# Edge-weight scaling of the weighted pass (pass 2) moved from the Vector engine to the Scalar engine

A Trainium2 kernel in raw Bass, reviewed for correctness before it was run.

## The reference

~~~python
import numpy as np
import jax
import jax.numpy as jnp
def _softmax(x, axis=-1):
    return jax.nn.softmax(x, axis=axis)
def _gelu(x):
    return jax.nn.gelu(x, approximate=True)
def _silu(x):
    return jax.nn.silu(x)
def _sigmoid(x):
    return jax.nn.sigmoid(x)
def _layernorm(x, axis=-1, eps=1e-05):
    m = jnp.mean(x, axis=axis, keepdims=True)
    v = jnp.var(x, axis=axis, keepdims=True)
    return (x - m) / jnp.sqrt(v + eps)
def _scatter_add(tgt, idx, src, axis=0):
    return tgt.at[idx].add(src)
def _segment_sum(src, seg, n):
    return jax.ops.segment_sum(src, seg, n)
kernel_name = 'mk_gnn_preln_d4_gnn_r8_3bf275'
def setup_inputs(seed: int=0):
    np.random.seed(seed)
    _w = jnp.asarray
    def _rec_inputs():
        import jax
        import jax.numpy as jnp
        _gk = jax.random.key(seed)
        x = -0.0005121 + 1.001 * jax.random.normal(jax.random.fold_in(_gk, 1), (6250, 64), jnp.float32)
        src = jax.random.randint(jax.random.fold_in(_gk, 2), (200000,), 0, 6250, jnp.int32)
        dst = jax.random.randint(jax.random.fold_in(_gk, 3), (200000,), 0, 6250, jnp.int32)
        _o = jnp.argsort(dst, stable=True)
        src = src[_o]
        dst = dst[_o]
        edge_type_8 = jax.random.randint(jax.random.fold_in(_gk, 13), (200000,), 0, 8, jnp.int32)
        edge_weight = jax.random.uniform(jax.random.fold_in(_gk, 14), (200000,), jnp.float32, 0.0, 1)
        return (x, src, dst, edge_type_8, edge_weight)
    x, src, dst, edge_type_8, edge_weight = _rec_inputs()
    def _L0_gnn_setup():
        import jax, jax.numpy as jnp
        import numpy as np
        N_NODES = 6250
        key = jax.random.key(seed)
        k = jax.random.split(key, 7)
        N, E, D = (N_NODES, 100000, 64)
        x = jax.random.normal(k[0], (N, D), dtype=jnp.float32)
        edge_src = jax.random.randint(k[1], (E,), 0, N, dtype=jnp.int32)
        edge_dst = jax.random.randint(k[2], (E,), 0, N, dtype=jnp.int32)
        s1 = 1.0 / np.sqrt(D)
        w1 = jax.random.uniform(k[3], (D, D), jnp.float32, -s1, s1)
        b1 = jax.random.uniform(k[4], (D,), jnp.float32, -s1, s1)
        w2 = jax.random.uniform(k[5], (D, D), jnp.float32, -s1, s1)
        b2 = jax.random.uniform(k[6], (D,), jnp.float32, -s1, s1)
        return {'x': x, 'edge_src': edge_src, 'edge_dst': edge_dst, 'w1': w1, 'b1': b1, 'w2': w2, 'b2': b2}
    _L0_gnn_all = _L0_gnn_setup()
    _L0_gnn_in = {k: v for k, v in _L0_gnn_all.items() if k in ('w1', 'b1', 'w2', 'b2')}
    del _L0_gnn_all
    def _L1_gnn_setup():
        import jax, jax.numpy as jnp
        import numpy as np
        N_NODES = 12500
        N_EDGES = 200000
        IN_CH = 64
        OUT_CH = 64
        key = jax.random.key(seed)
        k1, k2, k3, k4 = jax.random.split(key, 4)
        x = jax.random.normal(k1, (N_NODES, IN_CH), dtype=jnp.float32)
        edge_index = jax.random.randint(k2, (2, N_EDGES), 0, N_NODES, dtype=jnp.int64)
        W1 = jax.random.normal(k3, (2 * IN_CH, OUT_CH), dtype=jnp.float32) * (1.0 / np.sqrt(2 * IN_CH))
        b1 = jnp.zeros((OUT_CH,), dtype=jnp.float32)
        W2 = jax.random.normal(k4, (OUT_CH, OUT_CH), dtype=jnp.float32) * (1.0 / np.sqrt(OUT_CH))
        b2 = jnp.zeros((OUT_CH,), dtype=jnp.float32)
        return {'x': x, 'edge_index': edge_index, 'W1': W1, 'b1': b1, 'W2': W2, 'b2': b2}
    _L1_gnn_all = _L1_gnn_setup()
    _L1_gnn_in = {k: v for k, v in _L1_gnn_all.items() if k in ('W1', 'b1', 'W2', 'b2')}
    del _L1_gnn_all
    def _L2_gnn_setup():
        import jax, jax.numpy as jnp
        import numpy as np
        N_NODES = 6250
        N_EDGES = 100000
        D_IN = 64
        D_OUT = 64
        key = jax.random.key(seed)
        ks = jax.random.split(key, 8)
        feat = jax.random.normal(ks[0], (N_NODES, D_IN), dtype=jnp.float32)
        weight = jax.random.uniform(ks[1], (N_EDGES,), dtype=jnp.float32)
        W_self = jax.random.normal(ks[2], (D_OUT, D_IN), dtype=jnp.float32) * 0.1
        b_self = jax.random.normal(ks[3], (D_OUT,), dtype=jnp.float32) * 0.1
        W_neigh = jax.random.normal(ks[4], (D_OUT, D_IN), dtype=jnp.float32) * 0.1
        b_neigh = jax.random.normal(ks[5], (D_OUT,), dtype=jnp.float32) * 0.1
        src = jax.random.randint(ks[6], (N_EDGES,), 0, N_NODES, dtype=jnp.int64)
        dst = jax.random.randint(ks[7], (N_EDGES,), 0, N_NODES, dtype=jnp.int64)
        return {'feat': feat, 'weight': weight, 'W_self': W_self, 'b_self': b_self, 'W_neigh': W_neigh, 'b_neigh': b_neigh, 'src': src, 'dst': dst}
    _L2_gnn_all = _L2_gnn_setup()
    _L2_gnn_in = {k: v for k, v in _L2_gnn_all.items() if k in ('W_self', 'b_self', 'W_neigh', 'b_neigh')}
    del _L2_gnn_all
    def _L3_gnn_setup():
        import jax, jax.numpy as jnp
        import numpy as np
        N_NODES = 6250
        N_EDGES = 100000
        D_IN, D_HID, D_OUT = (64, 64, 64)
        N_REL, N_BASES = (8, 4)
        def _per_edge_inv_deg(dst, edge_type, n_nodes, n_rel):
            deg = jnp.zeros((n_rel, n_nodes), jnp.float32).at[edge_type, dst].add(1.0)
            return 1.0 / jnp.maximum(deg[edge_type, dst], 1.0)
        def _rgcn_conv(x, src, dst, edge_type, inv_deg, basis, comp, root, bias):
            n_nodes = x.shape[0]
            xs = x[src]
            c = comp[edge_type]
            m = c[:, 0:1] * (xs @ basis[0])
            for b in range(1, basis.shape[0]):
                m = m + c[:, b:b + 1] * (xs @ basis[b])
            agg = jax.ops.segment_sum(m * inv_deg[:, None], dst, num_segments=n_nodes)
            return agg + x @ root + bias
        key = jax.random.key(seed)
        ks = jax.random.split(key, 12)
        x = jax.random.normal(ks[0], (N_NODES, D_IN), dtype=jnp.float32)
        src = jax.random.randint(ks[1], (N_EDGES,), 0, N_NODES)
        dst = jax.random.randint(ks[2], (N_EDGES,), 0, N_NODES)
        edge_index = jnp.stack([src, dst]).astype(jnp.int64)
        edge_type = jax.random.randint(ks[3], (N_EDGES,), 0, N_REL).astype(jnp.int64)
        s = 0.1
        return {'x': x, 'edge_index': edge_index, 'edge_type': edge_type, 'basis1': jax.random.normal(ks[4], (N_BASES, D_IN, D_HID), jnp.float32) * s, 'comp1': jax.random.normal(ks[5], (N_REL, N_BASES), jnp.float32) * s, 'root1': jax.random.normal(ks[6], (D_IN, D_HID), jnp.float32) * s, 'bias1': jnp.zeros((D_HID,), jnp.float32), 'basis2': jax.random.normal(ks[7], (N_BASES, D_HID, D_OUT), jnp.float32) * s, 'comp2': jax.random.normal(ks[8], (N_REL, N_BASES), jnp.float32) * s, 'root2': jax.random.normal(ks[9], (D_HID, D_OUT), jnp.float32) * s, 'bias2': jnp.zeros((D_OUT,), jnp.float32)}
    _L3_gnn_all = _L3_gnn_setup()
    _L3_gnn_in = {k: v for k, v in _L3_gnn_all.items() if k in ('basis1', 'comp1', 'root1', 'bias1', 'basis2', 'comp2', 'root2', 'bias2')}
    del _L3_gnn_all
    return {'x': x, 'src': src, 'dst': dst, 'edge_type_8': edge_type_8, 'edge_weight': edge_weight, 'L0_gnn_w1': _L0_gnn_in['w1'], 'L0_gnn_b1': _L0_gnn_in['b1'], 'L0_gnn_w2': _L0_gnn_in['w2'], 'L0_gnn_b2': _L0_gnn_in['b2'], 'L1_gnn_W1': _L1_gnn_in['W1'], 'L1_gnn_b1': _L1_gnn_in['b1'], 'L1_gnn_W2': _L1_gnn_in['W2'], 'L1_gnn_b2': _L1_gnn_in['b2'], 'L2_gnn_W_self': _L2_gnn_in['W_self'], 'L2_gnn_b_self': _L2_gnn_in['b_self'], 'L2_gnn_W_neigh': _L2_gnn_in['W_neigh'], 'L2_gnn_b_neigh': _L2_gnn_in['b_neigh'], 'L3_gnn_basis1': _L3_gnn_in['basis1'], 'L3_gnn_comp1': _L3_gnn_in['comp1'], 'L3_gnn_root1': _L3_gnn_in['root1'], 'L3_gnn_bias1': _L3_gnn_in['bias1'], 'L3_gnn_basis2': _L3_gnn_in['basis2'], 'L3_gnn_comp2': _L3_gnn_in['comp2'], 'L3_gnn_root2': _L3_gnn_in['root2'], 'L3_gnn_bias2': _L3_gnn_in['bias2']}
def reference(x, src, dst, edge_type_8, edge_weight, L0_gnn_w1, L0_gnn_b1, L0_gnn_w2, L0_gnn_b2, L1_gnn_W1, L1_gnn_b1, L1_gnn_W2, L1_gnn_b2, L2_gnn_W_self, L2_gnn_b_self, L2_gnn_W_neigh, L2_gnn_b_neigh, L3_gnn_basis1, L3_gnn_comp1, L3_gnn_root1, L3_gnn_bias1, L3_gnn_basis2, L3_gnn_comp2, L3_gnn_root2, L3_gnn_bias2):
    import jax
    import jax.numpy as jnp
    def _L0_gnn_ref(x, edge_src, edge_dst, w1, b1, w2, b2):
        import jax, jax.numpy as jnp
        import numpy as np
        N_NODES = 6250
        N = N_NODES
        ones = jnp.ones(edge_src.shape[0], dtype=jnp.float32)
        out_deg = jax.ops.segment_sum(ones, edge_src, num_segments=N)
        in_deg = jax.ops.segment_sum(ones, edge_dst, num_segments=N)
        prod = out_deg[edge_src] * in_deg[edge_dst]
        prod = jnp.where(prod == 0, 1.0, prod)
        norm = jax.lax.rsqrt(prod)
        msg = x[edge_src] * norm[:, None]
        agg = jax.ops.segment_sum(msg, edge_dst, num_segments=N)
        h = jnp.einsum('nd,dh->nh', agg, w1) + b1
        h = jax.nn.gelu(h, approximate=False)
        out = jnp.einsum('nh,hd->nd', h, w2) + b2
        return out
    def _L1_gnn_ref(x, edge_index, W1, b1, W2, b2):
        import jax, jax.numpy as jnp
        import numpy as np
        N_NODES = 12500
        N_EDGES = 200000
        IN_CH = 64
        OUT_CH = 64
        src = edge_index[0]
        dst = edge_index[1]
        xi = x[dst]
        xj = x[src]
        h = jnp.concatenate([xi, xj - xi], axis=-1)
        h = jax.nn.relu(h @ W1 + b1)
        h = jax.nn.relu(h @ W2 + b2)
        out = jax.ops.segment_max(h, dst, num_segments=x.shape[0])
        return jnp.where(jnp.isfinite(out), out, jnp.zeros_like(out))
    def _L2_gnn_ref(feat, weight, W_self, b_self, W_neigh, b_neigh, src, dst):
        import jax, jax.numpy as jnp
        import numpy as np
        N_NODES = 6250
        N_EDGES = 100000
        D_IN = 64
        D_OUT = 64
        n = feat.shape[0]
        msg = feat[src] * weight[:, None]
        neigh_sum = jax.ops.segment_sum(msg, dst, num_segments=n)
        deg = jax.ops.segment_sum(jnp.ones_like(weight), dst, num_segments=n)
        h_neigh = neigh_sum / jnp.maximum(deg, 1.0)[:, None]
        rst = feat @ W_self.T + b_self + (h_neigh @ W_neigh.T + b_neigh)
        return rst
    def _L3_gnn_ref(x, edge_index, edge_type, basis1, comp1, root1, bias1, basis2, comp2, root2, bias2):
        import jax, jax.numpy as jnp
        import numpy as np
        N_NODES = 6250
        N_EDGES = 100000
        D_IN, D_HID, D_OUT = (64, 64, 64)
        N_REL, N_BASES = (8, 4)
        def _per_edge_inv_deg(dst, edge_type, n_nodes, n_rel):
            deg = jnp.zeros((n_rel, n_nodes), jnp.float32).at[edge_type, dst].add(1.0)
            return 1.0 / jnp.maximum(deg[edge_type, dst], 1.0)
        def _rgcn_conv(x, src, dst, edge_type, inv_deg, basis, comp, root, bias):
            n_nodes = x.shape[0]
            xs = x[src]
            c = comp[edge_type]
            m = c[:, 0:1] * (xs @ basis[0])
            for b in range(1, basis.shape[0]):
                m = m + c[:, b:b + 1] * (xs @ basis[b])
            agg = jax.ops.segment_sum(m * inv_deg[:, None], dst, num_segments=n_nodes)
            return agg + x @ root + bias
        src, dst = (edge_index[0], edge_index[1])
        inv_deg = _per_edge_inv_deg(dst, edge_type, x.shape[0], comp1.shape[0])
        h = _rgcn_conv(x, src, dst, edge_type, inv_deg, basis1, comp1, root1, bias1)
        h = jax.nn.relu(h)
        return _rgcn_conv(h, src, dst, edge_type, inv_deg, basis2, comp2, root2, bias2)
    edge_index = jnp.stack([src, dst])
    h = jnp.maximum(_layernorm(x, axis=-1), 0.0)
    x = x + _L0_gnn_ref(h, src, dst, L0_gnn_w1, L0_gnn_b1, L0_gnn_w2, L0_gnn_b2)
    h = jnp.maximum(_layernorm(x, axis=-1), 0.0)
    x = x + _L1_gnn_ref(h, edge_index, L1_gnn_W1, L1_gnn_b1, L1_gnn_W2, L1_gnn_b2)
    h = jnp.maximum(_layernorm(x, axis=-1), 0.0)
    x = x + _L2_gnn_ref(h, edge_weight, L2_gnn_W_self, L2_gnn_b_self, L2_gnn_W_neigh, L2_gnn_b_neigh, src, dst)
    h = jnp.maximum(_layernorm(x, axis=-1), 0.0)
    x = x + _L3_gnn_ref(h, edge_index, edge_type_8, L3_gnn_basis1, L3_gnn_comp1, L3_gnn_root1, L3_gnn_bias1, L3_gnn_basis2, L3_gnn_comp2, L3_gnn_root2, L3_gnn_bias2)
    return x
_drawn_inputs = setup_inputs
def setup_inputs(seed=0):
    import zlib
    import numpy as np
    out = dict(_drawn_inputs(seed))
    spreads = {'L1_gnn_b1': (0.0, 0.1),
     'L1_gnn_b2': (0.0, 0.1),
     'L3_gnn_bias1': (0.0, 0.1),
     'L3_gnn_bias2': (0.0, 0.1)}
    factors = {'L0_gnn_b1': 2.982}
    for name, (base, spread) in spreads.items():
        noise = np.random.default_rng([zlib.crc32(name.encode()), seed]).standard_normal(out[name].shape)
        drawn = base * np.exp(spread * noise) if base else spread * noise
        out[name] = jnp.asarray(drawn.astype(out[name].dtype))
    for name, factor in factors.items():
        out[name] = (out[name] * factor).astype(out[name].dtype)
    return out
~~~

## The kernel before

This version passed the check below.

Parts that the change does not touch are left out, as marked.

~~~python
import concourse.bass as bass
from concourse import mybir
from contextlib import ExitStack
N = 6250
E = 200000
D = 64
T = 8
NB = 4
P = 128
J = 50
NPAD = P * J
ST = 2
GH = 2
G = ST * GH
SH = P * GH
SC = ST * SH
K = 8
KD = 4
NI = -(-E // (SC * K))
NS = NI * K
EP = NS * SC
EH = EP // ST
NCH = NS * G
AW = D + T
JG = 10
NG = J // JG
HB = 16
HQ = 2
NHB = NCH // HB
PEEL = 2
EPS = 1e-5
ROUND = 1.5 * 2.0 ** 23
CH = 128
NC = EP // CH
CP = 112
CK = NC // CP
WN = 2
NGRP = -(-(NC + NPAD // WN) // P)
TP = NGRP * P
BS = P // WN
NF = 4
CW = (J + T) * WN
SLOTS = TP * WN
JB = 5
JA = J // JB
BY_PRODUCT = {1: (1, 4, 6), 2: (0, 1, 2, 4, 5, 6), 3: (), 4: ()}
MIDROW = (EH - SH * 2) * ST + (P - 1) * 2 * G + G + GH - 1
def gnn_kernel(nc, x, src, dst, typ, wgt, dst_row, prev_row, typ_row,
               gcn_w1, gcn_b1, gcn_w2, gcn_b2,
               edge_w1, edge_b1, edge_w2, edge_b2,
               self_wT, self_b, neigh_wT, neigh_b,
               basis1, comp1, root1, bias1, basis2, comp2, root2, bias2, out):
    f32, f16, bf16, i32 = mybir.dt.float32, mybir.dt.float16, mybir.dt.bfloat16, mybir.dt.int32
    ALU = mybir.AluOpType
    ACT = mybir.ActivationFunctionType
    AX = mybir.AxisListType
    tab = nc.dram_tensor("node_table", [NPAD, D], f32).ap()
    ytab = nc.dram_tensor("typed_table", [NPAD * T, D], f32).ap()
    spread = nc.dram_tensor("spread_table", [EP + NPAD, AW], f32).ap()
    scans = nc.dram_tensor("scan_rows", [EP, D], f32).ap()
    flags_d = nc.dram_tensor("keep_and_type_rows", [2, EP], bf16).ap()
    ctab = nc.dram_tensor("chunk_table", [NC, NF * CH], f32).ap()
    keep_d = nc.dram_tensor("step_keeps", [NGRP, P], bf16).ap()
    group_d = nc.dram_tensor("node_group_rows", [NS, P], f16).ap()
    sums_d = nc.dram_tensor("slot_sums", [NPAD + SLOTS, AW], f32).ap()
    with ExitStack() as ctx:
        def sb(name, shape, dt=f32):
            return ctx.enter_context(nc.sbuf_tensor(name, shape, dt))
        def sem(name):
            return ctx.enter_context(nc.semaphore(name))
        src_i = sb("src_i", [P, NCH + K * G], i32)
        srct_i = sb("srct_i", [P, NCH + K * G], i32)
        wgt_inv = sb("wgt_inv", [P, 2 * NCH])
        wgt_s, inv_s = wgt_inv[:, 0:NCH], wgt_inv[:, NCH:2 * NCH]
        keep0 = wgt_inv[:, 0:TP // 2].bitcast(bf16)
        hi_s = sb("hi_s", [P, NCH], f16)
        lo_s = sb("lo_s", [P, NCH], f16)
        xs = sb("xs", [P, J, D])
        hs = sb("hs", [P, J, D])
        ws = sb("ws", [P, J, D])
        big = sb("big", [P, 2 * J * D + J * AW])
        es, rs = (big[:, n * J * D:n * J * D + J * D].rearrange("p (j d) -> p j d", d=D) for n in range(2))
        ax = big[:, 2 * J * D:].rearrange("p (j d) -> p j d", d=AW)
        cnt = sb("cnt", [P, J, T])
        odeg = sb("odeg", [P, J])
        deg = sb("deg", [P, J])
        dmask = sb("dmask", [P, J])
        gcnf = sb("gcnf", [P, J])
        meanf = sb("meanf", [P, J])
        csum = sb("csum", [P, J])
        pre = sb("pre", [P, 1])
        st = [sb(f"st{n}", [P, J]) for n in range(3)]
        end_i = sb("end_i", [P, J], i32)
        start_i = sb("start_i", [P, J], i32)
        def part(t, n, w=NCH):
            return t[:, :, :].rearrange("p j d -> p (j d)")[:, n * w:n * w + w]
# ... lines 97 to 118 left out
        typc = sb("typc", [P, 1])
        pair = sb("pair", [P, ST])
        ones = sb("ones", [P, J])
        bd = {n: sb(f"bd_{n}", [P, P]) for n in ("g1", "g2", "ea", "eb", "sf", "ng", "r1", "r2", "w2")}
# ... lines 123 to 130 left out
        idx = sb("idx", [P, K, G], i32)
        gat = sb("gat", [P, K, GH, ST, D])
        flags = sb("flags", [P, 2, KD, SH], bf16)
        keep = flags[:, 0, :, :]
        typb = flags[:, 1, :, :]
        keep8 = flags[:, :, :, :].rearrange("p r k n -> p (r k) n")
        dmp = sb("dmp", [P, KD, ST, GH, D])
        scn = sb("scn", [P, 2, SH])
        group_t = scn[:, :, :].rearrange("p b n -> p (b n)")[0:NS // 4, 0:2 * P].bitcast(f16)
# ... lines 140 to 163 left out
        slt = sb("slot_scans", [AW, 2, P])
        chk = gat[:, 0:2, :, :, :].rearrange("p k g t d -> p (k g t d)")
        cst = gat[:, :, :, :, :].rearrange("p (b x) g t d -> p b (x g t d)", b=2)
        srw = dmp[:, 0:2, :, :, :].rearrange("p k t g d -> p k (t g d)")[:, :, 0:AW]
        cuts = [KD * G * AW] + [2 * G * D] * 2 + [2 * SH] * 5
        shared = sb("shared", [P, max(sum(cuts), 2 * 5 * T * D)])
        at = [sum(cuts[:n]) for n in range(len(cuts))]
        axe = shared[:, 0:cuts[0]].rearrange("p (k t g d) -> p k t g d", k=KD, t=ST, g=GH)
        axf, axl = (shared[:, a:a + c].rearrange("p (b g t d) -> p b g t d", b=2, g=GH, t=ST)
                    for a, c in zip(at[1:3], cuts[1:3]))
        fil, fit, tpr, hsm, zed = (shared[:, a:a + c].rearrange("p (b n) -> p b n", b=2)
# ... lines 175 to 182 left out
        ps = ctx.enter_context(nc.psum_tensor("ps", [P, 8 * 512], f32))
# ... lines 184 to 240 left out
        s_chosen = sem("nodes_of_groups_chosen")
        s_pick = sem("rows_picked")
        s_tabrdy = sem("table_values_ready")
        s_tab = sem("table_written")
# ... lines 245 to 250 left out
        s_idx = sem("index_slots_filled")
        s_gat = [sem(f"rows_gathered{k}") for k in range(K)]
        s_scl = sem("rows_scaled")
        s_turn = sem("rows_transposed")
        s_scan = sem("superchunks_scanned")
# ... lines 256 to 289 left out
        MLP = 1
        PADDED = [s for s in range(NS - K, NS) if EH + s * SH >= E]
        NPASS = 5
        idx_tab = [src_i, src_i, src_i, srct_i, srct_i]
        wgt_tab = [None, None, wgt_s, inv_s, inv_s]
        IDXF = NS + K
        def nth(q):
            return q - 1
        ORDER_T, ORDER_M = [], []
# ... lines 299 to 316 left out
        BY_VECTOR = [key for key in ORDER_T if key[0] != "g2"]
        PLAIN = [key for key in ORDER_M if key[0] not in ("y0", "y1")]
# ... lines 319 to 330 left out
        def since(eng, semaphore, value):
            if not isinstance(value, int) or value > 0:
                eng.wait_ge(semaphore, value)
        def steps(eng, count, per, body, lag=0, tail=0):
# ... lines 335 to 362 left out
        def dense(eng, body, trail):
            def unit(g):
                body(g, lambda m: not isinstance(g, int) or g >= m, lambda m: not isinstance(g, int) or g + m < NGRP)
            for g in range(2):
                unit(g)
# ... lines 368 to 374 left out
        def by_dma(q, n):
            return G - (n in BY_PRODUCT[q]), (GH - (n in BY_PRODUCT[q])) * (NS - K + n in PADDED)
        def gathered(q, s, c, n):
            done = sum(NI * by_dma(o, n)[0] - by_dma(o, n)[1] for o in range(1, q))
            per, left_out = by_dma(q, n)
            return 16 * (done + (c + 1) * per - left_out * is_at(s, NS - K + n))
        def products_until(q, c, n):
            done = NI * sum(len(BY_PRODUCT[o]) for o in range(1, q))
            return done + c * len(BY_PRODUCT[q]) + sum(m < n for m in BY_PRODUCT[q])
        def place(s, c, n, ahead):
            c1, n1 = c + (n + ahead) // K, (n + ahead) % K
            return s + ahead, c1, n1, not isinstance(s, int) or s + ahead < NS
        def product_bank(q, n):
            return bank(7 if q == MLP else 6 + n % 2, JB * D)
        def picked_until(q, c, n):
            if q == MLP:
                return products_until(q, c, n)
            return products_until(q, c, n - 1) if n else products_until(q, c, 0) - (K - 1 in BY_PRODUCT[q])
        def product_loads(q):
            return NI * sum(len(BY_PRODUCT[o]) > 0 for o in range(1, q))
        zero_rows = EP + NPAD
        zero_per = zrow // AW * P
# ... lines 397 to 400 left out
        def _(sp):
# ... lines 402 to 413 left out
            sp.wait_ge(s_flag, 1)
            for n, row in enumerate((keep_r, typ_r)):
                sp.dma_start(flags_d[n, :].rearrange("(p m) -> p m", p=P), row).then_inc(s_rowd, 16)
            sp.wait_ge(s_kpd, 16)
            sp.dma_start(keep0[0:AW, :], keep_d.rearrange("g u -> (g u)")[None, :].to_broadcast([AW, TP])).then_inc(s_kpl, 16)
            sp.wait_ge(s_zs, 1)
            for n, (w, b) in {"g1": (gcn_w1, gcn_b1), "g2": (gcn_w2, gcn_b2),
# ... lines 421 to 424 left out
                sp.dma_start(bd[n][D:P, D:P], w).then_inc(s_w, 16)
                if b is not None:
                    sp.dma_start(bias[n][:, :], b[None, :].to_broadcast([P, D])).then_inc(s_w, 16)
            for h in range(ST):
                sp.dma_start(eb2[D * h:D * h + D, :], edge_b2[:, None]).then_inc(s_w, 16)
            for n, (ba, co) in enumerate(((basis1, comp1), (basis2, comp2))):
# ... lines 431 to 441 left out
            sp.dma_start(ax, sums_d[0:NPAD, :].rearrange("(p j) d -> p j d", j=J)).then_inc(s_ax, 16)
            sp.dma_start(wgt_s, wgt).then_inc(s_wgt, 16)
            def table(q, rows):
                for g in range(NG):
# ... lines 446 to 454 left out
            def load_flags(s, h, n_rows, w):
                slots = keep8[:, KD * h:KD * h + KD, :] if n_rows == 1 else flags[:, :, 2 * h:2 * h + 2, :]
                for n in range(ST):
                    row = flags_d[0:n_rows, bass.ds(n * EH + s * SH, w * SH)][None, :, :].to_broadcast([D, n_rows, w * SH])
                    if n_rows == 1:
                        to = slots[D * n:D * n + D, :, :].rearrange("d k n -> d (k n)").unsqueeze(1)
                    else:
                        to = slots[D * n:D * n + D, :, :, :].rearrange("d r k n -> d r (k n)")
                    sp.dma_start(to, row).then_inc(s_keep[h], 16)
            def load_spread(s, h):
                sp.dma_start(axe[:, 2 * h:2 * h + 2, :, :, :].rearrange("p k t g d -> p (k t g d)"),
                             spread[bass.ds(s * SC, 2 * SC), :].rearrange("(p r) d -> p (r d)", p=P)
                             ).then_inc(s_axe[h], 16)
            def load_groups(c, h):
                rows = group_d[bass.ds(c * K + h * KD, KD), :].rearrange("k e -> (k e)")[None, :].to_broadcast([P, KD * P])
                sp.dma_start(grows[:, KD * h:KD * h + KD, :].rearrange("p k e -> p (k e)"), rows).then_inc(s_grl[h], 16)
            def edge_pass(q):
                if BY_PRODUCT[q]:
                    sp.wait_ge(s_grd, 16)
                    since(sp, s_msk, products_until(q, 0, 0))
                    for h in range(2):
                        load_groups(0, h)
# ... lines 477 to 484 left out
                def within(s):
                    return not isinstance(s, int) or s < NS
                def step(s, c, n, live):
                    if q != MLP and n % KD == 0 and live(KD) and within(s + KD):
# ... lines 489 to 493 left out
                    if q == MLP and n % 2 and within(s - 1 + KD):
                        sp.wait_ge(s_scan, nth(q) * NS + s + 1)
                        load_flags(s - 1 + KD, n // 2 % 2, 2, 2)
                    if BY_PRODUCT[q] and n % KD == KD - 1 and (not isinstance(c, int) or c + 1 < NI):
                        since(sp, s_msk, products_until(q, c, n + 1))
                        load_groups(c + 1, n // KD)
                eights(sp, step, 0, 1)
# ... lines 501 to 519 left out
        def _(pool):
# ... lines 521 to 547 left out
            nc.gpsimd.iota(typc[:, :], [[0, 1]], base=T - D, channel_multiplier=1, **loose)
            for n in range(ST):
                last = nc.gpsimd.memset(crow[n][:, :], 0.0)
            last.then_inc(s_const, 1)
# ... lines 552 to 570 left out
            def gather_chunks(x):
                nc.gpsimd.indirect_dma_start(chk[:, :], None, ctab[:, :],
                                             bass.IndirectOffsetOnAxis(ap=chunk_i[:, x:x + 1], axis=0)).then_inc(s_chk, 16)
            def scatter_slots(b):
                pool.wait_ge(s_srw, b + 1)
                nc.gpsimd.indirect_dma_start(sums_d[:, :], bass.IndirectOffsetOnAxis(ap=slot_i[:, b // 2, b % 2:b % 2 + 1], axis=0),
                                             srw[:, b % 2, :], None).then_inc(s_slot[b % 2], 16)
            pool.wait_ge(s_tbl, 1)
            for b in range(2):
                pool.wait_ge(s_ctd[b], 16 * 2 * ST)
            gather_chunks(0)
            for x in range(1, NGRP):
# ... lines 583 to 589 left out
            def edge_pass(q):
# ... lines 591 to 596 left out
                def step(s, c, k, live):
# ... lines 598 to 600 left out
                    for g in range(G):
                        if any(is_at(s, unit) for unit in PADDED) and g % ST == ST - 1:
                            continue
                        if k in BY_PRODUCT[q] and g == G - 1:
                            continue
                        nc.gpsimd.indirect_dma_start(gat[:, k, g // ST, g % ST, :], None, table[:, :],
                                                     bass.IndirectOffsetOnAxis(ap=idx[:, k, g:g + 1], axis=0)
                                                     ).then_inc(s_gat[k], 16)
                eights(pool, step, tail=1)
                for h in range(KD // 2):
# ... lines 611 to 613 left out
                for j in range(J):
                    nc.gpsimd.indirect_dma_start(es[:, j, :], None, scans[:, :],
                                                 bass.IndirectOffsetOnAxis(ap=end_i[:, j:j + 1], axis=0)
                                                 ).then_inc(s_ends[j // JG], 16)
            pool.wait_ge(s_zero, 16 * zero_parts)
            for j in range(J):
                if j % JG == 0:
                    pool.wait_ge(s_sprd, j // JG + 1)
                nc.gpsimd.indirect_dma_start(spread[:, :], bass.IndirectOffsetOnAxis(ap=start_i[:, j:j + 1], axis=0),
                                             ax[:, j, :], None).then_inc(s_scat, 16)
            for q in range(1, NPASS):
                edge_pass(q)
        @block.scalar
        def _(act):
            roots = [0]
            def root(c=slice(0, J)):
                roots[0] += 1
                act.wait_ge(s_sq, roots[0])
                nc.scalar.activation(st[1][:, c], st[0][:, c], ACT.Sqrt).then_inc(s_rt, 1)
            def keep_transposed(name, g):
                c = ORDER_T.index((name, g))
                act.wait_ge(s_lt, c + 1)
                since(act, s_lm, features_used(c))
                nc.scalar.copy(tsl[:, c % 2, :], wide(c % 2)).then_inc(s_lc, 1)
            def typed(m, g, some=range(JG)):
                for j in range(g * JG + some[0], g * JG + some[-1] + 1):
                    act.wait_ge(s_ym, m * J + j + 1)
                    y = j // 5
                    since(act, s_yd[y % 2], 16 * (m * NG + y // 2))
                    nc.scalar.copy(ysl[:, y % 2, j % 5, :], bank(4 + j % 2)).then_inc(s_ya, 1)
            def group(g):
                return slice(g * JG, g * JG + JG)
            def edge_pass(q):
                lag = 3 if q == MLP else 1
                def step(s, c, n, live):
                    b, k = n % 2, n % KD
                    if q == MLP and live(0):
                        act.wait_ge(s_axe[k // 2], 16 * (c * 2 + n // KD + 1))
                        since(act, s_turn, nth(q) * NS + s - 1)
                        for to, first in ((axf, 0), (axl, T)):
                            last = nc.scalar.copy(to[:, b, :, :, :].rearrange("p g t d -> p t g d"),
                                                  axe[:, k, :, :, first:first + D])
                        last.then_inc(s_axc, 1)
                    if q == MLP and live(2):
                        act.wait_ge(s_mlp, s - 1)
                        act.wait_ge(s_wsum, s - 1)
                        since(act, s_scan, nth(q) * NS + s - 3)
                        nc.scalar.activation(zed[:, b, :], bank(6, SH), ACT.Relu,
                                             bias=eb2[:, 0:1]).then_inc(s_zed, 1)
                        nc.scalar.copy(inv_s[:, bass.ds((s - 2) * G, G)], bank(6)[:, SH:SH + G]).then_inc(s_wev, 1)
                    if q == MLP and live(1):
                        act.wait_ge(s_hsum, s)
                        nc.scalar.activation(hsm[:, 1 - b, :], hsm[:, 1 - b, :], ACT.Relu).then_inc(s_relu, 1)
                    if live(lag):
                        c1, n1 = lagged(c, n, lag)
                        k1 = n1 % KD
                        act.wait_ge(s_back, nth(q) * NS + s - lag + 1)
                        since(act, s_dump[k1 // 2], 16 * (nth(q) * NI * 2 + c1 * 2 + n1 // KD))
                        nc.scalar.copy(dmp[:, k1, :, :, :],
                                       bank(2 + k1 % 2, G * D).rearrange("p (g t d) -> p t g d", g=GH, t=ST)
                                       ).then_inc(s_evac, 1)
                        if k1 % 2:
                            act.wait_ge(s_evac, nth(q) * NS + s - lag + 1)
                            act.dma_start(scans[bass.ds((s - lag - 1) * SC, 2 * SC), :].rearrange("(p r) d -> p (r d)", p=P),
                                          dmp[:, k1 - 1:k1 + 1, :, :, :].rearrange("p k t g d -> p (k t g d)")
                                          ).then_inc(s_dump[k1 // 2], 16)
                eights(act, step, lag)
            root()
            for n in range(4 * ST):
                for g in range(GH):
                    m = GH * n + g
                    act.wait_ge(s_ctt, m + 1)
                    since(act, s_ctd[n % 2], 16 * (n // 2))
                    nc.scalar.copy(cst[0:NS // 4, n % 2, :].rearrange("s (u f g e) -> s u f g e", u=2, f=NF, g=GH)[:, :, :, g, :],
                                   bank(4 + m % 4)[0:NS // 4, :].rearrange("s (f u e) -> s u f e", u=2, f=NF)
                                   ).then_inc(s_cte, 1)
                act.wait_ge(s_cte, GH * n + GH)
                rows = ctab[(n // 4 * NS + n % 4 * (NS // 4)) * 2:(n // 4 * NS + (n % 4 + 1) * (NS // 4)) * 2, :]
                act.dma_start(rows.rearrange("(s u) n -> s (u n)", u=2), cst[0:NS // 4, n % 2, :]).then_inc(s_ctd[n % 2], 16)
            act.wait_ge(s_grt, 1)
            nc.scalar.copy(group_t, bank(1)[0:NS // 4, :]).then_inc(s_grk, 1)
            act.wait_ge(s_grk, 1)
            act.dma_start(group_d.rearrange("(a s) p -> s a p", a=4), group_t.rearrange("s (a p) -> s a p", a=4)).then_inc(s_grd, 16)
            root()
            act.wait_ge(s_rowd, 32)
            def keep_keys(g, h, live):
                act.wait_ge(s_kt, g + 1)
                if live:
                    act.wait_ge(s_soh, 8 * g + 4 * h - 4)
                nc.scalar.copy(keys[:, :, h * BS:h * BS + BS],
                               bank(6, 3 * P).rearrange("p (f u) -> p f u", f=3)[:, :, h * BS:h * BS + BS]).then_inc(s_key, 1)
            def keep_slot_rows(b, h, live):
                act.wait_ge(s_bbk, b + 1)
                if live is not None:
                    act.wait_ge(s_slot[h], 16 * live)
                nc.scalar.copy(srw[:, h, :], bank(7, AW)).then_inc(s_srw, 1)
            keep_keys(0, 0, False)
            def group_of_steps(g, live, more):
                for n in range(8):
                    h = n // 4
                    for r in range(4):
                        act.wait_ge(s_stb, 32 * g + 4 * n + r + 1)
                        if n % 4 == 0 and r == 0 and live(1):
                            act.wait_ge(s_blk, 2 * g + h - 1)
# ... lines 718 to 774 left out
        def _(dve):
# ... lines 776 to 891 left out
            def count_sources(s, i, k, live):
                b = k % 2
                since(dve, s_hist, s - 1)
                onehots(oh[:, b, :, :, :], iota_hi[:, :, :], hi_s[:, bass.ds(s * HB, HB)])
                last = onehots(ol[:, b, :, 0:J, :], iota_r[:, 0:J, :], lo_s[:, bass.ds(s * HB, HB)])
                last.then_inc(s_oh, 1)
                if is_at(s, PEEL * 2 - 1):
# ... lines 899 to 910 left out
            def mask_sources(g):
                dve.wait_ge(s_chk, 16 * (g + 1))
                since(dve, s_kt, g)
                v.scalar_tensor_tensor(out=klm[:, :], in0=chk[:, 0:CH], scalar=sc_w[:, bass.ds(g, 1)], in1=chk[:, CH:2 * CH],
                                       op0=ALU.is_equal, op1=ALU.mult).then_inc(s_klm, 1)
            rsqrt(st[2][:, :])
# ... lines 917 to 921 left out
            link(v.scalar_tensor_tensor(out=ws[:, :, :], in0=hs[:, :, :], scalar=0.0, in1=cols(odeg[:, :]),
                                        op0=ALU.max, op1=ALU.mult))
            dve.wait_ge(s_ctt, GH * 4 * ST)
            for n in range(3):
                last = v.tensor_copy(x3[:, :, n * D:n * D + D], ws[:, :, :])
# ... lines 927 to 934 left out
            link(v.memset(pair[:, :], 0.0))
            for n in range(ST):
                link(v.memset(pair[D * n:D * n + D, n:n + 1], 1.0))
            dve.wait_ge(s_w, 16 * n_w)
# ... lines 939 to 958 left out
            def scan_block(b, h, first, live):
                dve.wait_ge(s_fwd, b + 1)
                if not first:
                    dve.wait_ge(s_bsc, b)
                if live:
                    dve.wait_ge(s_bbk, b - 1)
                for n in range(WN):
                    last = v.tensor_tensor_scan(slt[:, h, n * BS:n * BS + BS], keep0[0:AW, bass.ds(b * BS, BS)],
                                                bank(4 + h)[0:AW, 2 * P + n * BS:2 * P + n * BS + BS],
                                                slt[:, 1 - h, n * BS + BS - 1:n * BS + BS], ALU.mult, ALU.add)
# ... lines 969 to 995 left out
                    return a[:, c, :].rearrange("p (a b) d -> p a d b", b=JB)
                for n in range(3):
                    last = v.tensor_copy(x3p[:, n, c.start // JB:c.stop // JB, :, :], by_group(rows))
                    if n < 2:
                        link(last)
                        link(v.tensor_tensor(by_group(hs), by_group(rows), x3p[:, n, c.start // JB:c.stop // JB, :, :],
                                             ALU.subtract))
                        rows = hs
                return last
            def mask_groups(q, s, c, n):
                if n not in BY_PRODUCT[q]:
                    return
                h = n // KD
                dve.wait_ge(s_grl[h], 16 * (product_loads(q) + c + 1))
                since(dve, s_pgt, products_until(q, c, n - 1) if n else products_until(q, c, 0) - (K - 1 in BY_PRODUCT[q]))
                v.tensor_tensor(masks[:, n % 2, :, :], grows[:, n, :].unsqueeze(1).to_broadcast([P, JA, P]),
                                grp_id[:, :, :], ALU.is_equal).then_inc(s_msk, 1)
            def pick_nodes(q, s, c, n):
                if n not in BY_PRODUCT[q]:
                    return
                dve.wait_ge(s_pgt, products_until(q, c, n + 1))
                since(dve, s_turn, nth(q) * NS + s - (K - 1))
                since(dve, s_pick, products_until(q, c, n))
                v.scalar_tensor_tensor(out=picked[:, :, :], in0=node_id[:, :].unsqueeze(1).to_broadcast([P, D, JB]),
                                       scalar=nodes[:, bass.ds(s, 1)],
                                       in1=product_bank(q, n).rearrange("p (d b) -> p d b", b=JB),
                                       op0=ALU.is_equal, op1=ALU.mult).then_inc(s_chosen, 1)
                dve.wait_ge(s_chosen, products_until(q, c, n + 1))
                v.tensor_reduce(out=gat[:, n, GH - 1, ST - 1, :], in_=picked[:, :, :], axis=AX.X,
                                op=ALU.add).then_inc(s_pick, 1)
            def edge_pass(q):
                scale = wgt_tab[q]
                if BY_PRODUCT[q]:
                    if q != MLP:
                        since(dve, s_tab, 16 * NG * 2)
                        split_rows(hs, slice(0, J)).then_inc(s_x3p, 1)
                    for s in range(3):
                        mask_groups(q, s, 0, s)
                        if s == 0:
                            pick_nodes(q, 0, 0, 0)
                link(v.memset(scn[:, 1, SH - 1:SH], 0.0))
                if q == MLP:
                    dve.wait_ge(s_crs, 1)
                    v.tensor_copy(fil[:, 1, SH - 1:SH], bank(6, 1))
                    link(v.tensor_copy(fit[:, 1, SH - 1:SH], ps[:, 512 * 6 + 1:512 * 6 + 2]))
                def step(s, c, n, live):
                    b = n % 2
                    if live(0):
                        dve.wait_ge(s_gat[n], gathered(q, s, c, n))
                        v.tensor_copy(idx[:, n, :], idx_tab[q][:, bass.ds((s + K) * G, G)]).then_inc(s_idx, 1)
                        if n in BY_PRODUCT[q] and scale is not None:
                            dve.wait_ge(s_pick, products_until(q, c, n + 1))
                        if scale is not None:
                            rows4 = gat[:, n, :, :, :].rearrange("p g t d -> p (g t) d")
                            v.tensor_tensor(rows4, rows4,
                                            scale[:, bass.ds(s * G, G)].unsqueeze(2).to_broadcast([P, G, D]),
                                            ALU.mult).then_inc(s_scl, 1)
                    if q == MLP and live(0):
                        s1, c1, n1, there = place(s, c, n, 1)
                        if there:
                            pick_nodes(q, s1, c1, n1)
                        dve.wait_ge(s_turn, nth(q) * NS + s + 1)
                        dve.wait_ge(s_keep[n // 2 % 2], flags_loaded(q, n // 2 % 2, c * 2 + n // KD + 1))
                        since(dve, s_fil, s)
                        v.tensor_tensor_scan(fil[:, b, :], keep[:, n % KD, :], bank(4 + b, SH),
                                             fil[:, 1 - b, SH - 1:SH], ALU.mult, ALU.add)
                        v.tensor_tensor_scan(fit[:, b, :], keep[:, n % KD, :], bank(4 + b)[:, SH:2 * SH],
                                             fit[:, 1 - b, SH - 1:SH], ALU.mult, ALU.add).then_inc(s_fil, 1)
                        dve.wait_ge(s_fil, s + 1)
                        since(dve, s_mlp, s - 1)
                        v.tensor_tensor(hsm[:, b, :], bank(b, SH), fil[:, b, :], ALU.add).then_inc(s_hsum, 1)
                        since(dve, s_wsum, s - 1)
                        v.scalar_tensor_tensor(out=tpr[:, b, :], in0=typb[:, n % KD, :], scalar=typc[:, 0:1],
                                               in1=fit[:, b, :], op0=ALU.is_equal, op1=ALU.mult
                                               ).then_inc(s_tpr, 1)
                    if live(1):
                        c1, n1 = lagged(c, n, 1)
                        if q == MLP:
                            dve.wait_ge(s_zed, s)
                            values, kept, op = zed[:, 1 - b, :], keep[:, n1 % KD, :], ALU.max
                        else:
                            dve.wait_ge(s_turn, nth(q) * NS + s)
                            dve.wait_ge(s_keep[n1 // KD], flags_loaded(q, n1 // KD, c1 + 1))
                            values, kept, op = bank(1 - b, SH), keep8[:, n1, :], ALU.add
                        since(dve, s_scan, nth(q) * NS + s - 1)
                        since(dve, s_back, nth(q) * NS + s - 2)
                        v.tensor_tensor_scan(scn[:, 1 - b, :], kept, values,
                                             scn[:, b, SH - 1:SH], ALU.mult, op).then_inc(s_scan, 1)
                    if live(0):
                        for ahead, work in ((1, pick_nodes), (3, mask_groups)):
                            s1, c1, n1, there = place(s, c, n, ahead)
                            if there and not (q == MLP and ahead == 1):
                                work(q, s1, c1, n1)
                eights(dve, step, 1, tail=1)
            def whole(result, scale, step):
                link(v.tensor_scalar(result, result, scale, -(step - 1) / (2.0 * step), ALU.mult, ALU.add))
                link(v.tensor_scalar(result, result, ROUND, None, ALU.add))
                link(v.tensor_scalar(result, result, ROUND, None, ALU.subtract))
            def row_of(result, e):
                link(v.tensor_scalar(row_h[:, :], e, float(EH), None, ALU.is_ge))
                link(v.scalar_tensor_tensor(out=row_u[:, :], in0=row_h[:, :], scalar=-float(EH), in1=e,
                                            op0=ALU.mult, op1=ALU.add))
                link(v.tensor_copy(row_q[:, :], row_u[:, :]))
# ... lines 1099 to 1233 left out
        def _(pe):
# ... lines 1235 to 1260 left out
            def turn_fields(n):
                t, a = n // 4, n % 4
                for g in range(GH):
                    m = GH * n + g
                    since(pe, s_cte, m - 3)
                    for f, rows in enumerate((f_win, f_src, f_col, f_typ)):
                        last = nc.tensor.transpose(bank(4 + m % 4)[0:NS // 4, f * P:f * P + P],
                                                   rows.rearrange("p (s g t) -> p g t s", g=GH, t=ST)
                                                   [:, g, t, a * (NS // 4):(a + 1) * (NS // 4)], ident[:, :])
                    last.then_inc(s_ctt, 1)
# ... lines 1271 to 1280 left out
            pe.wait_ge(s_fld, 1)
            for n in range(4 * ST):
                count_pair(PEEL + 2 * n)
                count_pair(PEEL + 2 * n + 1)
                turn_fields(n)
            with pe.Fori(PEEL + 8 * ST, NHB // 2 - 1) as i:
                count_pair(i)
            count_pair(NHB // 2 - 1)
# ... lines 1289 to 1388 left out
            def edge_pass(q):
                mlp = q == MLP
                lag = 2 if mlp else 1
                scaled = sum(w is not None for w in wgt_tab[:q])
                def by_edge(a, g):
                    return a.rearrange("d (p g) -> d g p", g=GH)[:, g, :]
                def multiply_rows(s, c, n, groups=range(JA)):
                    if n not in BY_PRODUCT[q]:
                        return
                    if groups[0] == 0:
                        pe.wait_ge(s_msk, products_until(q, c, n + 1))
                        since(pe, s_pick, picked_until(q, c, n))
                    for a in groups:
                        for t in range(3):
# ... lines 1403 to 1407 left out
                def multiply_some(s, c, k, live, groups):
                    s1, c1, n1, there = place(s, c, k, 2)
                    if live(0) and there:
                        multiply_rows(s1, c1, n1, groups)
                if BY_PRODUCT[q]:
                    pe.wait_ge(s_x3p, sum(len(BY_PRODUCT[o]) > 0 for o in range(1, q + 1)))
                    for s in range(2):
                        multiply_rows(s, 0, s)
                def step(s, c, k, live):
                    b = k % 2
                    if live(0):
                        if wgt_tab[q] is not None:
                            pe.wait_ge(s_scl, scaled * NS + s + 1)
                        else:
                            pe.wait_ge(s_gat[k], gathered(q, s, c, k))
                            if k in BY_PRODUCT[q]:
                                pe.wait_ge(s_pick, products_until(q, c, k + 1))
                        if mlp:
                            since(pe, s_hsum, s - 1)
# ... lines 1427 to 1429 left out
                        for g in range(GH):
                            last = nc.tensor.transpose(by_edge(bank(b, SH), g),
                                                       gat[:, k, g, :, :].rearrange("p t d -> p (t d)"), ident[:, :])
                        if mlp:
                            pe.wait_ge(s_axc, s + 1)
# ... lines 1435 to 1442 left out
                    if mlp and live(1):
# ... lines 1444 to 1449 left out
                        for g in range(GH):
                            last = nc.tensor.matmul(bank(6)[:, SH + ST * g:SH + ST * g + ST], by_edge(tpr[:, 1 - b, :], g),
                                                    pair[:, :], start=True, stop=True)
                        last.then_inc(s_wsum, 1)
# ... lines 1454 to 1512 left out
def kernel(**inputs):
# ... lines 1514 to 1517 left out
    a = {k: _np.asarray(v) for k, v in inputs.items()}
    def pad(row, value):
        return _np.concatenate([row, _np.full(EP - E, value, row.dtype)])
    def by_superchunk(row):
        return _np.ascontiguousarray(row.reshape(ST, NS, P, GH).transpose(2, 1, 3, 0).reshape(P, NCH))
    dst = pad(a["dst"], NPAD - 1)
    src = pad(a["src"], NPAD - 1)
# ... lines 1525 to 1540 left out
    for name, value in data:
        arrays[f"in_{name}"] = _np.ascontiguousarray(value)
        args.append(nc.dram_tensor(f"in_{name}", value.shape, _mybir.dt.from_np(value.dtype), kind="ExternalInput").ap())
    out = nc.dram_tensor("out_0", (N, D), _mybir.dt.float32, kind="ExternalOutput").ap()
# ... lines 1545 to 1548 left out
~~~

## The change

In pass 2 the gathered source rows are multiplied by their edge weights before the PE transposes them. The change takes that multiply off the busy Vector engine and gives it to the Scalar engine as four in-place `ACT.Copy` activations, each with a per-partition `scale` column taken from `wgt_s`. The Scalar engine takes over the wait on `s_pick` and the increment of `s_scl`, and gets a wait on `s_gat` of its own. Passes 3 and 4 keep their Vector multiply by `inv_s`.

~~~diff
--- before.py
+++ after.py
@@ -42,8 +42,9 @@
 CW = (J + T) * WN
 SLOTS = TP * WN
 JB = 5
 JA = J // JB
+WEIGHTED = 2
 BY_PRODUCT = {1: (1, 4, 6), 2: (0, 1, 2, 4, 5, 6), 3: (), 4: ()}
 MIDROW = (EH - SH * 2) * ST + (P - 1) * 2 * G + G + GH - 1
 def gnn_kernel(nc, x, src, dst, typ, wgt, dst_row, prev_row, typ_row,
                gcn_w1, gcn_b1, gcn_w2, gcn_b2,
@@ -663,8 +664,16 @@
                         nc.scalar.copy(inv_s[:, bass.ds((s - 2) * G, G)], bank(6)[:, SH:SH + G]).then_inc(s_wev, 1)
                     if q == MLP and live(1):
                         act.wait_ge(s_hsum, s)
                         nc.scalar.activation(hsm[:, 1 - b, :], hsm[:, 1 - b, :], ACT.Relu).then_inc(s_relu, 1)
+                    if q == WEIGHTED and live(0):
+                        act.wait_ge(s_gat[n], gathered(q, s, c, n))
+                        if n in BY_PRODUCT[q]:
+                            act.wait_ge(s_pick, products_until(q, c, n + 1))
+                        for m in range(G):
+                            row = gat[:, n, m // ST, m % ST, :]
+                            last = nc.scalar.activation(row, row, ACT.Copy, scale=wgt_s[:, bass.ds(s * G + m, 1)])
+                        last.then_inc(s_scl, 1)
                     if live(lag):
                         c1, n1 = lagged(c, n, lag)
                         k1 = n1 % KD
                         act.wait_ge(s_back, nth(q) * NS + s - lag + 1)
@@ -1042,11 +1051,9 @@
                     b = n % 2
                     if live(0):
                         dve.wait_ge(s_gat[n], gathered(q, s, c, n))
                         v.tensor_copy(idx[:, n, :], idx_tab[q][:, bass.ds((s + K) * G, G)]).then_inc(s_idx, 1)
-                        if n in BY_PRODUCT[q] and scale is not None:
-                            dve.wait_ge(s_pick, products_until(q, c, n + 1))
-                        if scale is not None:
+                        if q > WEIGHTED:
                             rows4 = gat[:, n, :, :, :].rearrange("p g t d -> p (g t) d")
                             v.tensor_tensor(rows4, rows4,
                                             scale[:, bass.ds(s * G, G)].unsqueeze(2).to_broadcast([P, G, D]),
                                             ALU.mult).then_inc(s_scl, 1)
~~~

## The check

The check is the build for the chip, then a run in the instruction-level simulator with its race detector on. The run must end, and the outputs must be finite and agree with the reference within bounds. The ways it can end:

A. it passes
B. a data race: two accesses to the same memory (SBUF, PSUM or DRAM) that nothing orders, a PSUM bank conflict among them
C. a semaphore race: a wait that different increments can meet, or an increment or clear that is not ordered with a wait and can change what the wait sees
D. deadlock or hang: instructions wait on each other for ever, whether the build finds the cycle, the simulator stops, or the run times out
E. NaN or inf turns up in an output or on the way
F. wrong values: finite, but they differ from the reference by more than the check allows
G. a read of memory that was never written or still holds another tile's data, or an access out of bounds
H. the build refuses the kernel: no space, an operand or instruction that the hardware rules do not allow, or a check of the builder such as low-precision accumulation
I. the chip stops the program with an error

## The review, before the run

**Least trusted place: the new gather wait, in the last block of eight.** The Scalar engine now runs `act.wait_ge(s_gat[n], gathered(q, s, c, n))`. `gathered` subtracts `left_out * is_at(s, NS - K + n)`, because the pool skips gathers for padded superchunks: `if any(is_at(s, unit) for unit in PADDED) and g % ST == ST - 1: continue`.

`is_at` is used there as a Python truth value, so it can only be true where `s` is a Python integer, that is, outside a `Fori` body. Engines whose step depends on the end of the pass ask for that, among them `eights(pool, step, tail=1)`, `eights(dve, step, 1, tail=1)` and `eights(sp, step, 0, 1)`. The Scalar engine still calls `eights(act, step, lag)`, and the signature `steps(..., lag=0, tail=0)` gives no static last block. Until now nothing in the Scalar step needed one.

In numbers:
- NI = 49, NS = 392, EH = 100352. `EH + s * SH >= E` first holds at s = 390, so PADDED = [390, 391], slots 6 and 7.
- Slot 6 in pass 2 is by product, so `per` = 3 and `left_out` = 1. Pass 1 also has 3 and 1, so `done` = 49·3 − 1 = 146.
- The pool delivers 146 + 147 − 1 = 292 gathers on `s_gat[6]` by the end of pass 2, a value of 4672.
- In a dynamic last block the Scalar engine waits for 16·(146 + 49·3) = 4688. That is 16 more than will arrive.
- Slot 7 would be short by two gathers (32) in the same way.

No later increment rescues it. After its loop the pool gathers into `es` on `s_ends`, and pass 3 gathers need the table that pass 2 has yet to produce. The Scalar engine stops at s = 390 and the 391st `s_scl` increment never comes. The PE then stops at its `s_scl` wait, the Vector engine at `s_turn`, and the pool before its end gathers. The helper bodies of `steps` and `eights` are not shown, so a last block peeled regardless of `tail` would be the only escape. The Vector call passes a lag and `tail=1` together, which argues that a lag alone does not peel it.

**Steady-state order.** Scalar step s scales s, then evacuates s−1 after `s_back`. The PE turns s after `s_scl`, then sends back s−1. The pick for s is issued in Vector step s−1 and needs the product of s, which the PE makes in its step s−2. There is no cycle here.

**`s_scl` counts.** Pass 2 gives NS increments from the Scalar engine. Passes 3 and 4 give NS each from the Vector engine under `if q > WEIGHTED`. The PE waits for `scaled * NS + s + 1` with `scaled` = 0, 1, 2, which matches. The two producers are separated by the table write between passes.

**`gat` slot.** The DMA and the Vector `tensor_reduce` write it, the Scalar engine scales it in place behind `s_gat` and `s_pick`, and the PE reads it behind `s_scl`. `pick_nodes` reuses the slot behind `s_turn`, which now follows the scaling. Putting the increment on the last of four in-order activations matches the existing `s_axc` pattern.

**`wgt_s`.** The Scalar engine has no visible direct wait on `s_wgt`. Its first step waits for `s_pick` at n = 0, a Vector event of pass 2, and the Vector engine had to have the weights ready for the old multiply. This is probably ordered, though the `s_wgt` wait is not shown.

**Dropped Vector wait on `s_pick`.** Passes 3 and 4 have empty `BY_PRODUCT`, so nothing is lost.

**Shapes and numerics.** Each `row` is [P, 64] fp32, and the scale is [P, 1] at column `s * G + m`. The order m = g·ST + t matches the old `"p g t d -> p (g t) d"`. The product stays fp32. A register-offset scale column leaves a small build doubt, although dynamic `[P, 1]` scalars are already used on the Vector engine.

Chances: A 9%, B 2%, C 3%, D 81%, E 0.5%, F 1%, G 0.5%, H 2.5%, I 0.5%.

Forecast: D

## The result

The version deadlocked.

~~~text
DeadlockException: Deadlock detected!
simulate(): machine quiescent with 5 timeline(s) still parked — deadlock:
  core 0 I-13266: parked on SemWait { wait: SyncWait { sync_type: semaphore, id: 179, ant_name: Some("rows_scaled"), wait_mode: sem_ge_imm, wait_value: Some(391), wait_reg: None }, receive_overhead_ns: 12 }
  core 0 I-2171: parked on SemWait { wait: SyncWait { sync_type: semaphore, id: 184, ant_name: Some("scan_rows_dumped0"), wait_mode: sem_ge_imm, wait_value: Some(3136), wait_reg: None }, receive_overhead_ns: 8 }
  core 0 I-477: parked on SemWait { wait: SyncWait { sync_type: semaphore, id: 184, ant_name: Some("scan_rows_dumped0"), wait_mode: sem_ge_imm, wait_value: Some(3136), wait_reg: None }, receive_overhead_ns: 0 }
  core 0 I-4796: parked on SemWait { wait: SyncWait { sync_type: semaphore, id: 177, ant_name: Some("rows_gathered6"), wait_mode: sem_ge_reg, wait_value: None, wait_reg: Some("Activation_tmp_4792") }, receive_overhead_ns: 4 }
  core 0 I-7677: parked on SemWait { wait: SyncWait { sync_type: semaphore, id: 180, ant_name: Some("rows_transposed"), wait_mode: sem_ge_imm, wait_value: Some(783), wait_reg: None }, receive_overhead_ns: 11 }
  Core 0: ACT waits for PL, PL waits for ACT.
  The program has branches, so an instruction said to be still to come may never run.
  Core 0: ACT is stuck at I-4796 (RegisterAlu, just before kernel.py:674): rows_gathered6 (Sem177) is 4672 and must be >= 4688. PL I-2419 (DMACopy, kernel.py:607) would add 16, but comes 158 instructions after I-2171, where PL is stuck; 19 more instructions would add to it.
  Core 0: PL is stuck at I-2171 (EventSemaphore, just before kernel.py:616): scan_rows_dumped0 (Sem184) is 3120 and must be >= 3136. ACT I-4657 (DMACopy, kernel.py:686) adds 16 on each pass of its loop, and ACT is stuck in that loop at I-4796; 9 more instructions would add to it.
  Core 0: SP is stuck at I-477 (EventSemaphore, just before kernel.py:504): scan_rows_dumped0 (Sem184) is 3120 and must be >= 3136. ACT I-4657 (DMACopy, kernel.py:686) adds 16 on each pass of its loop, and ACT is stuck in that loop at I-4796; 9 more instructions would add to it.
  Core 0: PE is stuck at I-13266 (EventSemaphore, just before kernel.py:1438): rows_scaled (Sem179) is 390 and must be >= 391. ACT I-4538 (Activation, kernel.py:674) adds 1 on each pass of its loop, and ACT is stuck in that loop at I-4796; 55 more instructions would add to it.
  ... the rest is left out
~~~

## The repair

A later version passed the same check. Against the failing version:

~~~diff
--- before.py
+++ after.py
@@ -680,19 +680,19 @@
                         since(act, s_dump[k1 // 2], 16 * (nth(q) * NI * 2 + c1 * 2 + n1 // KD))
                         nc.scalar.copy(dmp[:, k1, :, :, :],
                                        bank(2 + k1 % 2, G * D).rearrange("p (g t d) -> p t g d", g=GH, t=ST)
                                        ).then_inc(s_evac, 1)
                         if k1 % 2:
                             act.wait_ge(s_evac, nth(q) * NS + s - lag + 1)
                             act.dma_start(scans[bass.ds((s - lag - 1) * SC, 2 * SC), :].rearrange("(p r) d -> p (r d)", p=P),
                                           dmp[:, k1 - 1:k1 + 1, :, :, :].rearrange("p k t g d -> p (k t g d)")
                                           ).then_inc(s_dump[k1 // 2], 16)
-                eights(act, step, lag)
+                eights(act, step, lag, tail=1)
             root()
             for n in range(4 * ST):
                 for g in range(GH):
                     m = GH * n + g
                     act.wait_ge(s_ctt, m + 1)
                     since(act, s_ctd[n % 2], 16 * (n // 2))
                     nc.scalar.copy(cst[0:NS // 4, n % 2, :].rearrange("s (u f g e) -> s u f g e", u=2, f=NF, g=GH)[:, :, :, g, :],
                                    bank(4 + m % 4)[0:NS // 4, :].rearrange("s (f u e) -> s u f e", u=2, f=NF)
                                    ).then_inc(s_cte, 1)
~~~

## Why

The fault lies between the new wait `act.wait_ge(s_gat[n], gathered(q, s, c, n))` and the unchanged call `eights(act, step, lag)`.

`gathered` corrects its total by `left_out * is_at(s, NS - K + n)`, because the pool skips gathers for padded superchunks: `if any(is_at(s, unit) for unit in PADDED) and g % ST == ST - 1`. Both sides need `s` to be a known integer in the last block of eight. The pool, Vector and SP calls ask for that with `tail=1` or a last argument of 1. The Scalar call did not, and its step now holds a wait that needs it.

**The numbers.** NS is 392, NI is 49 and PADDED is [390, 391]. Superchunk 390 is slot 6, which is by product in passes 1 and 2.
- Each pass therefore issues 3 gathers per trip into slot 6, less one in the last trip, which makes 146.
- The pool delivers 292 gathers over two passes, so `s_gat[6]` reaches 292 · 16 = 4672.
- Without the correction the Scalar wait is (146 + 147) · 16 = 4688.

The tool prints this pair: "is 4672 and must be >= 4688". The ACT wait is `sem_ge_reg`, on `Activation_tmp_4792`, and ACT is said to be stuck in a loop. The waits printed for the PE and for `rows_transposed` are `sem_ge_imm`. So `s` was a loop register on the Scalar engine in its last trip.

**Order of events.**
- ACT, in step 390, reaches the `s_gat[6]` wait. Later in that same step stand the scaling, the `s_scl` increment, the evacuation of superchunk 389, and the dump of superchunks 388 and 389.
- PL has left its pass 2 loop, skipped gather included. It waits for `scan_rows_dumped0` >= 3136, and its next slot 6 gather comes 158 instructions after that wait.
- `s_dump[0]` gets two increments per trip, so two passes give 4 · 49 · 16 = 3136. It stands at 3120. The missing one is the dump of superchunks 388 and 389 (issued in step 390, where `n1` = 5 and `k1` = 1), which ACT holds behind its own gather wait.

ACT thus waits for an increment that PL can only make after its dump wait, and PL waits for a dump that ACT can only make after its gather wait.

The others follow. PE needs `rows_scaled` 391 and has 390. SP waits for the same 3136. The `rows_transposed` wait for 783 = 392 + 391 fits the Vector step 391 waiting for the turn of superchunk 390.

**The repair.** Its single changed line, `eights(act, step, lag, tail=1)`, gives the Scalar engine the last block that the pool, Vector and SP calls already ask for. `is_at` can then be true, and the slot 6 wait becomes 4672, which is exactly what the pool delivers. Slot 7 is cured as well: it would have asked for 32 too much, since `left_out` is 2 there. This is a cure and no loosening, because the wait still covers every gather that was issued. The repair has no unrelated lines, and the moved multiply and its `s_scl` counts stay as they were.

The bodies of `steps`, `eights` and `is_at` are left out, so how `tail=1` makes the last block static is inferred from the wait modes and from the repaired run.

## On a chip

A chip would hang too: the semaphore counts are fixed by the program, and no timing brings the missing 16. The Trainium skill's page "Debugging Trainium Hangs" lists an unsatisfiable set of semaphore waits as a cause of kernel hangs; no chip run is shown.

## The review in hindsight

The review chose the right letter and the right place. The deciding step was to set the Scalar call `eights(act, step, lag)` beside `eights(pool, step, tail=1)` and `eights(dve, step, 1, tail=1)`, and to ask which engine's `s` can make `is_at` true. It then put numbers to both sides, 4672 against 4688 on `s_gat[6]`, and the tool printed exactly these.

It also named the stopping points of the PE at the 391st `s_scl`, of the Vector engine at `s_turn`, and of the pool before its end gathers, and the message bears out all three. It marked the unseen helper bodies as the one way out and gave a reason against it from the Vector call. It shows no real flaw.

## What to carry to other kernels

When a wait moves to another engine, check that its value is computed the same way there. A term that is true only for a constant loop index needs that engine's loop to peel the trips in which the term should hold. Work out the awaited total of the last trip for both engines and compare it with what the producer really issues, skipped items included. A wait that is too high by one increment can close a cycle when the producer's next increment lies behind the waiter's own later work.
